# A change to a kernel

A Trainium2 kernel in Tile for eight cores. Each change is traced through the code before it is run; then its result is given, and at the end why.

## The inputs

From the reference program:

~~~python
kernel_name = 'mk_cond_resid_d4_seqx_r2_9fddeb'
~~~

The reference program's inputs, by name, type and shape, before any split over the cores:

~~~text
x: bfloat16 [4, 1024, 512]
cond_1024: bfloat16 [4, 512]
L1_cond_Wx: bfloat16 [512, 2048]
L1_cond_Wh: bfloat16 [512, 2048]
L1_cond_b: bfloat16 [2048]
L2_cond_W_f: bfloat16 [512, 512]
L2_cond_b_f: bfloat16 [512]
L2_cond_W_i: bfloat16 [512, 512]
L2_cond_b_i: bfloat16 [512]
L2_cond_W_h: bfloat16 [512, 512]
L2_cond_b_h: bfloat16 [512]
L3_cond_Wx: bfloat16 [512, 2048]
L3_cond_Wh: bfloat16 [512, 2048]
L3_cond_b: bfloat16 [2048]
~~~

## The kernel

This version passes the check below. Lines that stand in the diff are not repeated here, as marked.

~~~python
from concourse import mybir
import concourse.bass as bass
from concourse.masks import make_identity
from concourse.replica_groups import get_cc_xor_peer_info
ACT = mybir.ActivationFunctionType
OP = mybir.AluOpType
AX = mybir.AxisListType
BF = mybir.dt.bfloat16
# ... lines 9 to 15 stand in the diff
def input_shard_spec():
    return {}
def prefix_tree(eng, v, keep=lambda i: i):
    s = 1
    while s < 1024:
        a, c = v[:, 2 * s - 1::2 * s], v[:, s - 1::2 * s]
        keep(eng.tensor_tensor(out=a, in0=a, in1=c, op=OP.add))
        s *= 2
    s = 256
    while s >= 1:
        a, c = v[:, 3 * s - 1::2 * s], v[:, 2 * s - 1:1024 - s:2 * s]
        keep(eng.tensor_tensor(out=a, in0=a, in1=c, op=OP.add))
        s //= 2
def sequential(tc, ins, out):
    nc = tc.nc
    x, cond = ins["x"], ins["cond_1024"]
    with tc.sbuf_pool(name="seq", bufs=1) as sb, tc.psum_pool(name="seq_ps", bufs=2) as ps:
        ident = sb.tile([128, 128], BF, name="s_ident")
        make_identity(nc, ident[:])
        iota = sb.tile([128, 1024], F32, name="s_iota")
        nc.gpsimd.iota(iota[:], pattern=[[1, 1024]], base=0, channel_multiplier=0, allow_small_or_imprecise_dtypes=True)
        ones = sb.tile([128, 1024], F32, name="s_ones")
        nc.vector.memset(ones[:], 1.0)
        rows = sb.tile([128, 128], BF, name="s_rows")
        nc.vector.memset(rows[:], 0.0)
        nc.sync.dma_start(out=rows[0:16, :], in_=cond.rearrange("b (k p) -> (b k) p", p=128))
        nc.sync.dma_start(out=rows[16:32, :], in_=ins["L1_cond_b"].rearrange("(k p) -> k p", p=128))
        nc.sync.dma_start(out=rows[32:48, :], in_=ins["L3_cond_b"].rearrange("(k p) -> k p", p=128))
        for g, nm in enumerate(("L2_cond_b_f", "L2_cond_b_i", "L2_cond_b_h")):
            nc.sync.dma_start(out=rows[48 + 4 * g:52 + 4 * g, :], in_=ins[nm].rearrange("(k p) -> k p", p=128))
        vec = sb.tile([128, 64], F32, name="s_vec")
        pv = ps.tile([128, 1024], BF, name="s_pt")
        nc.tensor.transpose(pv[:, 0:128], rows[:], ident[:])
# ... lines 49 to 57 stand in the diff
                    nc.tensor.transpose(pt[:, t * 128:(t + 1) * 128], xs[:, t, k * 128:(k + 1) * 128], ident[:])
                ax = sb.tile([128, 1024], F32, name="s_f0")
                pi = sb.tile([128, 1024], F32, name="s_f1")
                cum = sb.tile([128, 1024], F32, name="s_f2")
                st = sb.tile([128, 4], F32, name="s_st")
                nc.scalar.activation(ax[:], pt[:], ACT.Abs, accum_out=st[:, 0:1])
                nc.vector.reciprocal(st[:, 0:1], st[:, 0:1])
                nc.vector.tensor_scalar(out=st[:, 0:1], in0=st[:, 0:1], scalar1=2.0, scalar2=None, op0=OP.mult)
                nc.scalar.activation(pi[:], ax[:], ACT.Exp, scale=st[:, 0:1], accum_out=st[:, 1:2])
# ... lines 67 to 76 stand in the diff
            nc.sync.dma_start(out=Wx[:], in_=ins[layer + "_cond_Wx"][:, :].rearrange("(k p) n -> p k n", p=128))
            nc.sync.dma_start(out=Wh[:], in_=ins[layer + "_cond_Wh"][:, :].rearrange("(k p) n -> p k n", p=128))
            h = sb.tile([128, 4, 4], BF, name="s_h")
            c = sb.tile([128, 4, 4], F32, name="s_c")
            nc.vector.tensor_copy(h[:], h0)
            nc.vector.memset(c[:], 0.0)
            with tc.For_i(0, 1024) as t:
                xt = sb.tile([128, 4, 4], BF, name="s_xt")
                nc.vector.tensor_copy(xt[:].unsqueeze(3), X[:, :, :, bass.ds(t, 1)])
                p = ps.tile([128, 16, 4], F32, name="s_pg")
                for M in range(16):
                    for k in range(4):
                        nc.tensor.matmul(p[:, M], Wx[:, k, M * 128:(M + 1) * 128], xt[:, k], start=(k == 0), stop=False)
                    for k in range(4):
                        nc.tensor.matmul(p[:, M], Wh[:, k, M * 128:(M + 1) * 128], h[:, k], start=False, stop=(k == 3))
                a = sb.tile([128, 16, 4], F32, name="s_a")
                nc.vector.tensor_tensor(out=a[:], in0=p[:], in1=bias.unsqueeze(2).to_broadcast([128, 16, 4]), op=OP.add)
                nc.scalar.activation(a[:, 0:12], a[:, 0:12], ACT.Sigmoid)
                nc.scalar.activation(a[:, 12:16], a[:, 12:16], ACT.Tanh)
                u = sb.tile([128, 4, 4], F32, name="s_u")
                nc.vector.tensor_tensor(out=u[:], in0=a[:, 0:4], in1=a[:, 12:16], op=OP.mult)
                nc.vector.tensor_tensor(out=c[:], in0=a[:, 4:8], in1=c[:], op=OP.mult)
                nc.vector.tensor_tensor(out=c[:], in0=c[:], in1=u[:], op=OP.add)
                nc.scalar.activation(u[:], c[:], ACT.Tanh)
                nc.vector.tensor_tensor(out=h[:], in0=a[:, 8:12], in1=u[:], op=OP.mult)
                nc.vector.tensor_tensor(out=X[:, :, :, bass.ds(t, 1)], in0=xt[:].unsqueeze(3), in1=h[:].unsqueeze(3), op=OP.add)
        lstm("L1", vec[:, 16:32])
        w2 = sb.tile([128, 4, 3, 512], BF, name="s_w2")
        for g, nm in enumerate(("L2_cond_W_f", "L2_cond_W_i", "L2_cond_W_h")):
            w2r = sb.tile([128, 4, 512], BF, name="s_w2r")
            nc.sync.dma_start(out=w2r[:], in_=ins[nm][:, :].rearrange("(m p) d -> p m d", p=128))
            for k in range(4):
                pt = ps.tile([128, 1024], BF, name="s_pt")
                for m in range(4):
                    nc.tensor.transpose(pt[:, m * 128:(m + 1) * 128], w2r[:, m, k * 128:(k + 1) * 128], ident[:])
                nc.vector.tensor_copy(w2[:, k, g], pt[:, 0:512])
# ... lines 113 to 119 stand in the diff
                n = sb.tile([128, 1024], F32, name="s_f2")
                s = sb.tile([128, 1024], F32, name="s_f3")
                for c in range(2):
                    sl = slice(c * 512, (c + 1) * 512)
# ... lines 124 to 130 stand in the diff
                nc.vector.tensor_tensor(out=f[:], in0=f[:], in1=s[:], op=OP.mult)
                nc.vector.tensor_tensor(out=i_[:], in0=i_[:], in1=s[:], op=OP.mult)
                nc.vector.tensor_tensor(out=n[:], in0=n[:], in1=i_[:], op=OP.mult)
                nc.vector.tensor_scalar(out=f[:], in0=f[:], scalar1=eps[:], scalar2=None, op0=OP.add)
                nc.vector.tensor_tensor_scan(out=s[:, ::-1], data0=f[:, ::-1], data1=ones[:], initial=1.0, op0=OP.mult, op1=OP.mult)
# ... lines 136 to 153 stand in the diff
    out = outs[0]
    pid = nc.partition_id()
    half = nc.snap(pid % 2)
    b = nc.snap(pid // 2)
    partner = nc.snap(b * 2 + (1 - half))
    groups = [list(range(8))]
    with tc.sbuf_pool(name="sb", bufs=1) as sb, tc.psum_pool(name="ps", bufs=8) as ps:
        def psum(shape, dt=F32):
            t = ps.tile([128, 1024 // (1 if dt == BF else 2)], dt, name="pst", tag="g")
            n = 1
            for s in shape[1:]:
                n *= s
            ap = t[:, 0:n]
            if len(shape) == 3:
                ap = ap.rearrange("p (a b) -> p a b", a=shape[1])
            return ap
        xd = sb.tile([128, 8, 256], BF, name="xd")
        xt = sb.tile([128, 4, 512], BF, name="xt")
        rows = sb.tile([128, 128], BF, name="rows")
        nc.sync.dma_start(
            out=xd[:],
            in_=x[bass.ds(b, 1), :, bass.ds(half * 256, 256)].rearrange("o (c p) d -> p (o c) d", p=128),
        )
        nc.sync.dma_start(
            out=xt[:],
            in_=x[bass.ds(b, 1), bass.ds(half * 512, 512), :].rearrange("o (c p) d -> p (o c) d", p=128),
        )
        nc.vector.memset(rows[:], 0.0)
        nc.sync.dma_start(out=rows[0:4, :], in_=cond[bass.ds(b, 1), :].rearrange("o (k p) -> (o k) p", p=128))
        nc.sync.dma_start(out=rows[4:6, :], in_=cond[bass.ds(b, 1), bass.ds(half * 256, 256)].rearrange("o (k p) -> (o k) p", p=128))
        nc.sync.dma_start(out=rows[6:22, :], in_=ins["L1_cond_b"].rearrange("(k p) -> k p", p=128))
        rows2 = sb.tile([128, 128], BF, name="rows2")
        nc.vector.memset(rows2[:], 0.0)
        W = {}
        for nm in ("L1_cond_Wx", "L1_cond_Wh"):
            W[nm] = sb.tile([128, 4, 2048], BF, name=nm, tag=nm[3:])
            nc.sync.dma_start(out=W[nm][:], in_=ins[nm][:, :].rearrange("(k p) n -> p k n", p=128))
            if nm == "L1_cond_Wx":
                nc.sync.dma_start(out=rows2[0:16, :], in_=ins["L3_cond_b"].rearrange("(k p) -> k p", p=128))
                for g, nm2 in enumerate(("L2_cond_b_f", "L2_cond_b_i", "L2_cond_b_h")):
                    nc.sync.dma_start(out=rows2[16 + 4 * g:20 + 4 * g, :], in_=ins[nm2].rearrange("(k p) -> k p", p=128))
                w2raw = sb.tile([128, 3, 4, 512], BF, name="w2raw", tag="w2raw")
                for g, nm2 in enumerate(("L2_cond_W_f", "L2_cond_W_i", "L2_cond_W_h")):
                    nc.sync.dma_start(out=w2raw[:, g], in_=ins[nm2][:, :].rearrange("(m p) d -> p m d", p=128))
        ident = sb.tile([128, 128], BF, name="ident")
        make_identity(nc, ident[:])
        iota = sb.tile([128, 1028], F32, name="iota", tag="h0")[:, 0:1024]
        nc.gpsimd.iota(iota, pattern=[[1, 1024]], base=0, channel_multiplier=0, allow_small_or_imprecise_dtypes=True)
        ones = sb.tile([128, 1024], F32, name="ones")
        nc.vector.memset(ones[:], 1.0)
        eps = sb.tile([128, 1], F32, name="eps")
        nc.vector.memset(eps[:], 1e-8)
        first8 = sb.tile([128, 8], F32, name="first8")
        nc.vector.memset(first8[:], 0.0)
# ... lines 208 to 214 stand in the diff
        c01 = sb.tile([128, 2], F32, name="c01")
        nc.vector.memset(c01[:, 0:1], 0.0)
        nc.vector.memset(c01[:, 1:2], 1.0)
        odd = sb.tile([128, 1], F32, name="odd")
        nc.vector.tensor_copy(odd[:], c01[:, bass.ds(half, 1)])
        even = sb.tile([128, 1], F32, name="even")
        nc.vector.tensor_scalar(out=even[:], in0=odd[:], scalar1=-1.0, scalar2=1.0, op0=OP.mult, op1=OP.add)
        NX = 2 * SWEEPS
        thr_in = sb.tile([128, 2], F32, name="thr_in")
        thr_all = sb.tile([128, 8, 2], F32, name="thr_all")
        l2_in = sb.tile([128, 8], F32, name="l2_in")
# ... lines 226 to 238 stand in the diff
            s1 = sb.tile([128, 2], F32, name="s1")
            sc = sb.tile([128, 2], F32, name="sc")
            Ssum = sb.tile([128, 2], F32, name="Ssum")
            idx = sb.tile([128, 2], F32, name="idx")
            keep = tc.keep_in_program_order
            def choose(j):
                v = pi[:, j]
                keep(nc.vector.tensor_scalar(out=cum[:, j], in0=v, scalar1=Ssum[:, j:j + 1], scalar2=0.001, op0=OP.mult, op1=OP.add))
                keep(nc.vector.tensor_scalar(out=v, in0=cum[:, j], scalar1=rv[:, j:j + 1], scalar2=0.0, op0=OP.is_le, op1=OP.add, accum_out=idx[:, j:j + 1]))
                keep(nc.vector.scalar_tensor_tensor(out=v, in0=iota, scalar=idx[:, j:j + 1], in1=ax[:, j], op0=OP.is_equal, op1=OP.mult, accum_out=thr_in[:, j:j + 1]))
            for j in (1, 0):
                pt = psum([128, 1024], BF)
                for t in range(8):
                    nc.tensor.transpose(pt[:, t * 128:(t + 1) * 128], xd[:, t, j * 128:(j + 1) * 128], ident[:])
                nc.scalar.activation(ax[:, j], pt, ACT.Abs, accum_out=s1[:, j:j + 1])
                nc.vector.reciprocal(sc[:, j:j + 1], s1[:, j:j + 1])
                nc.vector.tensor_scalar(out=sc[:, j:j + 1], in0=sc[:, j:j + 1], scalar1=2.0, scalar2=None, op0=OP.mult)
            pv = psum([128, 128], BF)
            nc.tensor.transpose(pv, rows[:], ident[:])
            vec = sb.tile([128, 32], F32, name="vec")
            nc.vector.tensor_copy(vec[:], pv[:, 0:32])
            h0 = vec[:, 0:4]
            rv = vec[:, 4:6]
            bias1 = vec[:, 6:22]
            base8 = sb.tile([128, 8], F32, name="base8")
            nc.vector.memset(base8[:], 0.0)
            nc.vector.tensor_scalar(out=base8[:, 0:4], in0=h0, scalar1=even[:], scalar2=None, op0=OP.mult)
            nc.scalar.activation(pi[:, 1], ax[:, 1], ACT.Exp, scale=sc[:, 1:2], accum_out=Ssum[:, 1:2])
            prefix_tree(nc.gpsimd, pi[:, 1], keep)
# ... lines 268 to 275 stand in the diff
            for k in range(4):
                pt = psum([128, 512], BF)
                for t in range(4):
                    nc.tensor.transpose(pt[:, t * 128:(t + 1) * 128], xt[:, t, k * 128:(k + 1) * 128], ident[:])
                nc.scalar.activation(xa[:, k], pt, ACT.Abs)
                nc.scalar.activation(xT[:, k], pt, ACT.Copy)
            pv = psum([128, 128], BF)
            nc.tensor.transpose(pv, rows2[:], ident[:])
            vec2 = sb.tile([128, 32], F32, name="vec2")
            nc.scalar.activation(vec2[:], pv[:, 0:32], ACT.Copy)
            bias3 = vec2[:, 0:16]
            bf_, bi_, bh_ = vec2[:, 16:20], vec2[:, 20:24], vec2[:, 24:28]
            w2 = sb.tile([128, 4, 3, 512], BF, name="w2")
            for g in range(3):
                for k in range(4):
                    pt = psum([128, 512], BF)
                    for m in range(4):
                        nc.tensor.transpose(pt[:, m * 128:(m + 1) * 128], w2raw[:, g, m, k * 128:(k + 1) * 128], ident[:])
                    nc.scalar.activation(w2[:, k, g], pt, ACT.Copy)
            cc.wait_inc(sems[NX], inc, acquire=[thr_all[:]])
# ... lines 296 to 303 stand in the diff
            xw = sb.tile([128, 16, 512], BF, name="xw")
# ... lines 305 to 326 stand in the diff
                        squares.pop(0)()
                    while changed:
# ... lines 329 to 390 stand in the diff
                            keep(nc.vector.scalar_tensor_tensor(
# ... lines 392 to 417 stand in the diff
                run_checks()
# ... lines 419 to 432 stand in the diff
                nc.vector.tensor_tensor(out=d[:, 8:9], in0=d[:, 8:9], in1=d[:, 11:12], op=OP.mult)
                nc.vector.tensor_tensor(out=okay[:], in0=d[:, 8:9], in1=d[:, 9:10], op=OP.mult)
            def load3(nm):
                W[nm] = sb.tile([128, 4, 2048], BF, name=nm, tag=nm[3:])
                nc.sync.dma_start(out=W[nm][:], in_=ins[nm][:, :].rearrange("(k p) n -> p k n", p=128))
            lstm(W["L1_cond_Wx"], W["L1_cond_Wh"], bias1, 0, chk[0])
            load3("L3_cond_Wx")
# ... lines 440 to 445 stand in the diff
                for k in range(4):
                    nc.tensor.matmul(p, w2[:, k, g, m * 128:(m + 1) * 128], X[:, k], start=(k == 0), stop=(k == 3))
                return p
            def l2tile(nm, tag):
                return sb.tile([128, 512], F32, name=nm, tag=tag, bufs=2)
            gs = sb.tile([128, 4, 512], F32, name="gs", tag="xTa")
            suf4 = sb.tile([128, 4, 512], F32, name="suf4", tag="w2raw")
            infos = {}
            for m in range(4):
                fgs[m], igs[m] = l2tile("fg", f"gate{m % 2}"), l2tile("ig", f"gate{2 + m % 2}")
                nc.scalar.activation(fgs[m][:], proj(0, m), ACT.Sigmoid, bias=bf_[:, m:m + 1])
                nc.scalar.activation(igs[m][:], proj(1, m), ACT.Sigmoid, bias=bi_[:, m:m + 1])
                if m == 0:
                    keep(nc.vector.scalar_tensor_tensor(out=gs[:, m], in0=fgs[m][:], scalar=eps[:], in1=igs[m][:], op0=OP.add, op1=OP.add))
                    keep(nc.vector.reciprocal(gs[:, m], gs[:, m]))
                else:
                    keep(nc.gpsimd.tensor_tensor(out=gs[:, m], in0=fgs[m][:], in1=igs[m][:], op=OP.add))
            def ratio(m):
                keep(nc.vector.tensor_tensor(out=fgs[m][:], in0=fgs[m][:], in1=gs[:, m], op=OP.mult))
                if m == 0:
                    keep(nc.vector.tensor_scalar(out=fgs[m][:], in0=fgs[m][:], scalar1=eps[:], scalar2=None, op0=OP.add))
                else:
                    nc.scalar.activation(fgs[m][:], fgs[m][:], ACT.Identity, bias=eps[:])
            def info(m):
                infos[m] = l2tile("info", "tch" if m % 2 else "u")
                keep(nc.vector.scalar_tensor_tensor(out=infos[m][:], in0=proj(2, m), scalar=bh_[:, m:m + 1], in1=igs[m][:], op0=OP.add, op1=OP.mult))
            def products(m, between=None):
                suf = suf4[:, m]
                keep(nc.vector.tensor_tensor_scan(out=suf[:, ::-1], data0=fgs[m][:, ::-1], data1=ones[:, 0:512], initial=1.0, op0=OP.mult, op1=OP.mult))
                keep(nc.vector.tensor_tensor_scan(out=Pc[:, m], data0=fgs[m][:], data1=ones[:, 0:512], initial=1.0, op0=OP.mult, op1=OP.mult))
                if between is not None:
                    between(m)
# ... lines 478 to 484 stand in the diff
            for m in range(1, 4):
                keep(nc.scalar.activation(gs[:, m], gs[:, m], ACT.Exp, scale=-1.0))
            ratio(0)
            products(0, info)
            for m in range(1, 4):
                info(m)
            for m in range(1, 4):
                ratio(m)
                sums(m - 1)
                products(m)
            inc = bcast(l2_all[:], l2_in[:], sems[NX + 1])
            sums(3)
            cc.wait_inc(sems[NX + 1], inc, acquire=[l2_all[:]])
            pq = sb.tile([128, 8], F32, name="pq")
            nc.vector.tensor_copy(pq[:].unsqueeze(1), l2_all[:, bass.ds(partner, 1), :])
            al = sb.tile([128, 4], F32, name="al")
            be = sb.tile([128, 4], F32, name="be")
            ga = sb.tile([128, 4], F32, name="ga")
            nc.vector.tensor_scalar(out=al[:], in0=pq[:, 0:4], scalar1=even[:], scalar2=odd[:], op0=OP.mult, op1=OP.add)
            nc.vector.scalar_tensor_tensor(out=be[:], in0=pq[:, 4:8], scalar=odd[:], in1=l2_in[:, 0:4], op0=OP.mult, op1=OP.mult)
            nc.vector.tensor_scalar(out=ga[:], in0=pq[:, 0:4], scalar1=odd[:], scalar2=even[:], op0=OP.mult, op1=OP.add)
            nc.vector.tensor_tensor(out=ga[:], in0=ga[:], in1=h0, op=OP.mult)
            for sl in (slice(384, 512), slice(0, 384)):
                for m in range(4):
                    nc.scalar.activation(Pc[:, m, sl], Pc[:, m, sl], ACT.Identity, scale=ga[:, m:m + 1], bias=be[:, m:m + 1])
# ... lines 510 to 541 stand in the diff
    with tc.If(redo > 0):
        sequential(tc, ins, out)
~~~

## The check

Each version is built for the chip and then run in the instruction-level simulator with its race detector on. The run must end, and the outputs must be finite and agree with the reference within bounds. A version can fail by a data race, a semaphore race, a deadlock, NaN or inf, wrong values, a read of memory that it has not written, or a refusal by the build. The simulator fills memory that was never written with NaN and refuses most reads of bytes that still belong to an earlier tile. Tile gives a tile its slot at its first write; tiles of one tag take their slots in the order in which the code first writes them, while other ready work may be reordered; a deadlock over slots is found when the kernel is built.

## Change 1, to the kernel above

~~~diff
--- before.py
+++ after.py
@@ -9,7 +9,9 @@
 F32 = mybir.dt.float32
 SWEEPS = 4
 T = 128
-NB = 4
+BLOCKS = ((0, 128), (128, 128), (256, 128), (384, 128))
+LAST_BLOCKS = ((0, 64), (64, 64), (128, 128), (256, 128), (384, 128))
+NL = len(LAST_BLOCKS)
 POOL, SP = mybir.EngineType.Pool, mybir.EngineType.SP
 CHIP_ARMS = 128
 GATES = (0, 3, 1, 2)
@@ -49,9 +51,13 @@
         nc.vector.tensor_copy(vec[:], pv[:, 0:64])
         h0 = vec[:, 0:16].rearrange("p (b k) -> p k b", k=4)
         X = sb.tile([128, 4, 4, 1024], BF, name="s_X")
-        for b in range(4):
+        def batch(k, b):
+            return X[:, k, bass.ds(b, 1), :].rearrange("p o t -> p (o t)")
+        with tc.For_i(0, 4) as b:
             xs = sb.tile([128, 8, 512], BF, name="s_xs")
-            nc.sync.dma_start(out=xs[:], in_=x[b].rearrange("(c p) d -> p c d", p=128))
+            nc.sync.dma_start(out=xs[:], in_=x[bass.ds(b, 1)].rearrange("o (c p) d -> p (o c) d", p=128))
+            rv = sb.tile([128, 4], F32, name="s_rv")
+            nc.vector.tensor_copy(rv[:], vec[:, bass.ds(b * 4, 4)])
             for k in range(4):
                 pt = ps.tile([128, 1024], BF, name="s_pt")
                 for t in range(8):
@@ -67,10 +73,10 @@
                 nc.vector.reciprocal(st[:, 1:2], st[:, 1:2])
                 prefix_tree(nc.vector, pi[:])
                 nc.vector.tensor_scalar(out=cum[:], in0=pi[:], scalar1=st[:, 1:2], scalar2=0.001, op0=OP.mult, op1=OP.add)
-                nc.vector.tensor_scalar(out=pi[:], in0=cum[:], scalar1=vec[:, b * 4 + k:b * 4 + k + 1], scalar2=0.0, op0=OP.is_le, op1=OP.add, accum_out=st[:, 2:3])
+                nc.vector.tensor_scalar(out=pi[:], in0=cum[:], scalar1=rv[:, k:k + 1], scalar2=0.0, op0=OP.is_le, op1=OP.add, accum_out=st[:, 2:3])
                 nc.vector.scalar_tensor_tensor(out=pi[:], in0=iota[:], scalar=st[:, 2:3], in1=ax[:], op0=OP.is_equal, op1=OP.mult, accum_out=st[:, 3:4])
                 nc.vector.tensor_scalar(out=ax[:], in0=ax[:], scalar1=st[:, 3:4], scalar2=1.0, op0=OP.is_ge, op1=OP.add)
-                nc.vector.tensor_tensor(out=X[:, k, b], in0=pt[:], in1=ax[:], op=OP.mult)
+                nc.vector.tensor_tensor(out=batch(k, b), in0=pt[:], in1=ax[:], op=OP.mult)
         def lstm(layer, bias):
             Wx = sb.tile([128, 4, 2048], BF, name="s_Wx")
             Wh = sb.tile([128, 4, 2048], BF, name="s_Wh")
@@ -113,7 +119,12 @@
         eps = sb.tile([128, 1], F32, name="s_eps")
         nc.vector.memset(eps[:], 1e-8)
         hid = sb.tile([128, 4, 1024], F32, name="s_hid")
-        for b in range(4):
+        with tc.For_i(0, 4) as b:
+            xb = sb.tile([128, 4, 1024], BF, name="s_xb")
+            hb = sb.tile([128, 4], F32, name="s_rv")
+            nc.vector.tensor_copy(hb[:], vec[:, bass.ds(b * 4, 4)])
+            for k in range(4):
+                nc.vector.tensor_copy(xb[:, k], batch(k, b))
             for m in range(4):
                 f = sb.tile([128, 1024], F32, name="s_f0")
                 i_ = sb.tile([128, 1024], F32, name="s_f1")
@@ -124,7 +135,7 @@
                     for g in range(3):
                         p = ps.tile([128, 512], F32, name="s_p2")
                         for k in range(4):
-                            nc.tensor.matmul(p[:], w2[:, k, g, m * 128:(m + 1) * 128], X[:, k, b, sl], start=(k == 0), stop=(k == 3))
+                            nc.tensor.matmul(p[:], w2[:, k, g, m * 128:(m + 1) * 128], xb[:, k, sl], start=(k == 0), stop=(k == 3))
                         nc.scalar.activation((f, i_, n)[g][:, sl], p[:], ACT.Identity if g == 2 else ACT.Sigmoid, bias=vec[:, 48 + 4 * g + m:49 + 4 * g + m])
                 nc.vector.scalar_tensor_tensor(out=s[:], in0=f[:], scalar=eps[:], in1=i_[:], op0=OP.add, op1=OP.add)
                 nc.vector.reciprocal(s[:], s[:])
@@ -136,18 +147,21 @@
                 nc.vector.tensor_tensor(out=n[:], in0=n[:], in1=s[:], op=OP.mult)
                 nc.vector.tensor_tensor_scan(out=s[:], data0=ones[:], data1=n[:], initial=0.0, op0=OP.mult, op1=OP.add)
                 nc.vector.tensor_tensor_scan(out=i_[:], data0=f[:], data1=ones[:], initial=1.0, op0=OP.mult, op1=OP.mult)
-                nc.vector.scalar_tensor_tensor(out=hid[:, m], in0=i_[:], scalar=vec[:, b * 4 + m:b * 4 + m + 1], in1=s[:], op0=OP.mult, op1=OP.add)
+                nc.vector.scalar_tensor_tensor(out=hid[:, m], in0=i_[:], scalar=hb[:, m:m + 1], in1=s[:], op0=OP.mult, op1=OP.add)
             for m in range(4):
-                nc.vector.tensor_tensor(out=X[:, m, b], in0=X[:, m, b], in1=hid[:, m], op=OP.add)
+                nc.vector.tensor_tensor(out=batch(m, b), in0=xb[:, m], in1=hid[:, m], op=OP.add)
         lstm("L3", vec[:, 32:48])
-        for b in range(4):
+        with tc.For_i(0, 4) as b:
             xs = sb.tile([128, 8, 512], BF, name="s_xs")
+            xb = sb.tile([128, 4, 1024], BF, name="s_xb")
+            for k in range(4):
+                nc.vector.tensor_copy(xb[:, k], batch(k, b))
             for t in range(8):
                 pt = ps.tile([128, 1024], BF, name="s_pt")
                 for k in range(4):
-                    nc.tensor.transpose(pt[:, k * 128:(k + 1) * 128], X[:, k, b, t * 128:(t + 1) * 128], ident[:])
+                    nc.tensor.transpose(pt[:, k * 128:(k + 1) * 128], xb[:, k, t * 128:(t + 1) * 128], ident[:])
                 nc.scalar.activation(xs[:, t], pt[:, 0:512], ACT.Copy)
-            nc.sync.dma_start(out=out[b].rearrange("(c p) d -> p c d", p=128), in_=xs[:])
+            nc.sync.dma_start(out=out[bass.ds(b, 1)].rearrange("o (c p) d -> p (o c) d", p=128), in_=xs[:])
 def kernel(tc, ins, outs):
     nc = tc.nc
     x, cond = ins["x"], ins["cond_1024"]
@@ -208,7 +222,9 @@
         nc.vector.memset(first8[:, 0:1], 1.0)
         is0 = sb.tile([128, 1], F32, name="is0")
         nc.vector.tensor_copy(is0[:], first8[:, bass.ds(pid, 1)])
-        chk = [sb.tile([128, 16], F32, name=f"chk{i}") for i in range(2)]
+        chk = [sb.tile([128, 3 * NL + 2], F32, name=f"chk{i}") for i in range(2)]
+        for t in chk:
+            nc.vector.memset(t[:], 0.0)
         okay = [sb.tile([128, 1], F32, name=f"okay{i}") for i in range(2)]
         ok_all = sb.tile([128, 8, 1], F32, name="ok_all")
         bad = sb.tile([128, 1], mybir.dt.int32, name="bad")
@@ -226,13 +242,18 @@
         l2_all = sb.tile([128, 8, 8], F32, name="l2_all")
         bnd_in = sb.tile([128, NX, 8], F32, name="bnd_in")
         bnd_all = [sb.tile([128, 8, 8], F32, name=f"bnd_all{i}") for i in range(NX)]
-        osb = [sb.tile([128, 512], BF, name=f"osb{i}") for i in range(NB)]
-        oall = [sb.tile([128, 7, 512], BF, name=f"oall{i}") for i in range(NB)]
-        shared = [thr_all[:], l2_all[:], ok_all[:]] + [t[:] for t in oall] + [t[:] for t in bnd_all]
-        with tc.collective(replica_groups=groups, shared_outs=shared, sems=NX + 3 + NB) as cc:
+        osb = [sb.tile([128, 512], BF, name=f"osb{i}") for i in range(NL)]
+        obuf = [sb.tile([128, 7, 512], BF, name=f"oall{i}") for i in range(4)]
+        oall = [obuf[0][0:64], obuf[0][64:128]] + [t[:] for t in obuf[1:]]
+        shared = [thr_all[:], l2_all[:], ok_all[:]] + [t[:] for t in obuf] + [t[:] for t in bnd_all]
+        with tc.collective(replica_groups=groups, shared_outs=shared, sems=NX + 3 + NL) as cc:
             sems = list(cc.sems)
             def bcast(dst, src, sem):
                 return cc.remote_dma_broadcast_einops(dst, src, remote_sem=sem, repeat="R p f -> S p R f")
+            def warm(n, src):
+                p = psum([128, 512])
+                for _ in range(n):
+                    nc.tensor.matmul(p, ident[:], src, start=True, stop=True)
             ax = sb.tile([128, 2, 1024], F32, name="ax", tag="big0")
             pi = sb.tile([128, 2, 1024], F32, name="pi", tag="big1")
             cum = sb.tile([128, 2056], F32, name="cum", tag="c0")[:, 0:2048].rearrange("p (a b) -> p a b", a=2)
@@ -268,8 +289,11 @@
             nc.scalar.activation(pi[:, 0], ax[:, 0], ACT.Exp, scale=sc[:, 0:1], accum_out=Ssum[:, 0:1])
             keep(nc.vector.reciprocal(Ssum[:], Ssum[:]))
             prefix_tree(nc.vector, pi[:, 0], keep)
-            choose(0)
-            choose(1)
+            for j in range(2):
+                choose(j)
+                spare = sb.tile([128, 512], BF, name="spare", tag="dh", bufs=2)
+                nc.scalar.activation(spare[:], pi[:, j, 0:512], ACT.Copy)
+                warm(9 if j == 0 else 4, spare[:])
             inc = bcast(thr_all[:], thr_in[:], sems[NX])
             xTa = sb.tile([128, 8, 512], BF, name="xTa", tag="xTa")
             xT, xa = xTa[:, 0:4], xTa[:, 4:8]
@@ -296,8 +320,8 @@
             thr = sb.tile([128, 4], F32, name="thr")
             nc.vector.tensor_copy(thr[:].rearrange("p (a b) -> p a b", a=2), thr_all[:, bass.ds(b * 2, 2), :])
             X = sb.tile([128, 4, 512], BF, name="X")
-            for B in reversed(range(NB)):
-                sl = slice(B * T, (B + 1) * T)
+            for lo, n in reversed(BLOCKS):
+                sl = slice(lo, lo + n)
                 for k in range(4):
                     nc.vector.tensor_scalar(out=xa[:, k, sl], in0=xa[:, k, sl], scalar1=thr[:, k:k + 1], scalar2=1.0, op0=OP.is_ge, op1=OP.add)
                 nc.vector.tensor_tensor(out=X[:, :, sl], in0=xT[:, :, sl], in1=xa[:, :, sl], op=OP.mult)
@@ -305,22 +329,22 @@
             hbuf = [sb.tile([128, 4, 514], BF, name=f"h{i}", tag=f"h{i}") for i in range(2)]
             cbuf = [sb.tile([128, 4, 514], F32, name=f"c{i}", tag=f"c{i}") for i in range(2)]
             def lstm(Wx, Wh, bias, x0, stats, finish=None):
-                todo, changed, squares = [], [], []
-                def change(sweep, B):
+                todo, changed, squares, done = [], [], [], []
+                def change(sweep, B, lo, n):
                     hp, hn = hbuf[(sweep + 1) % 2], hbuf[sweep % 2]
-                    sl = slice(B * T + 2, B * T + 2 + T)
-                    dh = sb.tile([128, 4, T], BF, name="dh", bufs=2)
-                    tail = sweep == SWEEPS and B < 2
-                    keep((nc.vector if tail else nc.gpsimd).tensor_tensor(out=dh[:], in0=hn[:, :, sl], in1=hp[:, :, sl], op=OP.subtract))
-                    col = 4 * (sweep - SWEEPS + 1) + B
+                    sl = slice(lo + 2, lo + 2 + n)
+                    dh = sb.tile([128, 4, T], BF, name="dh", bufs=2)[:, :, 0:n]
+                    tail = sweep == SWEEPS and B < 3
+                    keep((nc.vector if tail else nc.gpsimd).tensor_tensor(out=dh, in0=hn[:, :, sl], in1=hp[:, :, sl], op=OP.subtract))
+                    col = NL * (sweep - SWEEPS + 1) + B
                     def square():
-                        sq = sb.tile([128, 4, T], BF, name="sq", bufs=2)
+                        sq = sb.tile([128, 4, T], BF, name="sq", bufs=2)[:, :, 0:n]
                         if tail:
-                            keep(nc.vector.scalar_tensor_tensor(out=sq[:], in0=dh[:], scalar=1.0, in1=dh[:], op0=OP.mult, op1=OP.mult, accum_out=stats[:, col:col + 1]))
+                            keep(nc.vector.scalar_tensor_tensor(out=sq, in0=dh, scalar=1.0, in1=dh, op0=OP.mult, op1=OP.mult, accum_out=stats[:, col:col + 1]))
                         else:
-                            keep(nc.scalar.activation(sq[:], dh[:], ACT.Square, accum_out=stats[:, col:col + 1]))
+                            keep(nc.scalar.activation(sq, dh, ACT.Square, accum_out=stats[:, col:col + 1]))
                         if sweep < SWEEPS:
-                            keep(nc.scalar.activation(sq[:], hn[:, :, sl], ACT.Square, accum_out=stats[:, 8 + B:9 + B]))
+                            keep(nc.scalar.activation(sq, hn[:, :, sl], ACT.Square, accum_out=stats[:, 2 * NL + B:2 * NL + B + 1]))
                     squares.append(square)
                 def run_checks():
                     while squares:
@@ -329,62 +353,61 @@
                         change(*changed.pop(0))
                 def ends_changed():
                     cp, cn = cbuf[(SWEEPS + 1) % 2], cbuf[SWEEPS % 2]
-                    ends = slice(T + 1, NB * T + 2, T)
-                    dc = sb.tile([128, 4, NB], F32, name="dc", bufs=2)
+                    ends = slice(T + 1, 514, T)
+                    dc = sb.tile([128, 4, 4], F32, name="dc", bufs=2)
                     keep(nc.vector.tensor_tensor(out=dc[:], in0=cn[:, :, ends], in1=cp[:, :, ends], op=OP.subtract))
-                    keep(nc.vector.scalar_tensor_tensor(out=dc[:], in0=dc[:], scalar=1.0, in1=dc[:], op0=OP.mult, op1=OP.mult, accum_out=stats[:, 12:13]))
-                    keep(nc.vector.scalar_tensor_tensor(out=dc[:], in0=cn[:, :, ends], scalar=1.0, in1=cn[:, :, ends], op0=OP.mult, op1=OP.mult, accum_out=stats[:, 13:14]))
-                def gate(sweep, B, g):
+                    keep(nc.vector.scalar_tensor_tensor(out=dc[:], in0=dc[:], scalar=1.0, in1=dc[:], op0=OP.mult, op1=OP.mult, accum_out=stats[:, 3 * NL:3 * NL + 1]))
+                    keep(nc.vector.scalar_tensor_tensor(out=dc[:], in0=cn[:, :, ends], scalar=1.0, in1=cn[:, :, ends], op0=OP.mult, op1=OP.mult, accum_out=stats[:, 3 * NL + 1:3 * NL + 2]))
+                def gate(sweep, B, lo, n, g):
                     hp = hbuf[(sweep + 1) % 2]
-                    lo = B * T
                     last = sweep == SWEEPS
-                    on_pe = last and (g in (1, 2) or B == 0)
-                    p = psum([128, 4, T])
-                    gtile = sb.tile([128, 4, T], BF, name=f"gate{g}", bufs=2)
+                    on_pe = last and (g in (1, 2) or B < 2)
+                    p = psum([128, 4, n])
+                    gtile = sb.tile([128, 4, T], BF, name=f"gate{g}", bufs=2)[:, :, 0:n]
                     for m in range(4):
                         M = g * 4 + m
                         if on_pe:
-                            nc.tensor.matmul(p[:, m], ident[:], xw[:, M, lo:lo + T], start=True, stop=False)
+                            nc.tensor.matmul(p[:, m], ident[:], xw[:, M, lo:lo + n], start=True, stop=False)
                         for k in range(4):
                             if sweep == 0:
-                                nc.tensor.matmul(p[:, m], Wx[:, k, M * 128:(M + 1) * 128], X[:, k, lo:lo + T], start=(k == 0), stop=(k == 3))
+                                nc.tensor.matmul(p[:, m], Wx[:, k, M * 128:(M + 1) * 128], X[:, k, lo:lo + n], start=(k == 0), stop=(k == 3))
                             else:
-                                nc.tensor.matmul(p[:, m], Wh[:, k, M * 128:(M + 1) * 128], hp[:, k, lo + 1:lo + 1 + T], start=(k == 0 and not on_pe), stop=(k == 3))
-                    xws = xw[:, g * 4:g * 4 + 4, lo:lo + T]
+                                nc.tensor.matmul(p[:, m], Wh[:, k, M * 128:(M + 1) * 128], hp[:, k, lo + 1:lo + 1 + n], start=(k == 0 and not on_pe), stop=(k == 3))
+                    xws = xw[:, g * 4:g * 4 + 4, lo:lo + n]
                     fn = ACT.Tanh if g == 3 else ACT.Sigmoid
                     if sweep == 0:
-                        keep(nc.vector.tensor_tensor(out=xws, in0=p, in1=bias[:, g * 4:g * 4 + 4].unsqueeze(2).to_broadcast([128, 4, T]), op=OP.add))
-                        keep(nc.scalar.activation(gtile[:], xws, fn))
+                        keep(nc.vector.tensor_tensor(out=xws, in0=p, in1=bias[:, g * 4:g * 4 + 4].unsqueeze(2).to_broadcast([128, 4, n]), op=OP.add))
+                        keep(nc.scalar.activation(gtile, xws, fn))
                     else:
                         if not on_pe:
                             keep(nc.vector.tensor_tensor(out=p, in0=p, in1=xws, op=OP.add))
-                        keep(nc.scalar.activation(gtile[:], p, fn))
+                        keep(nc.scalar.activation(gtile, p, fn))
                     return gtile
-                def update(sweep, B, u, f, o):
+                def update(sweep, B, lo, n, u, f, o):
                     hn = hbuf[sweep % 2]
                     cp, cn = cbuf[(sweep + 1) % 2], cbuf[sweep % 2]
-                    lo = B * T
                     last = sweep == SWEEPS
                     for m in range(4):
                         init = cp[:, m, lo + 1:lo + 2] if sweep > 0 else 0.0
-                        keep(nc.vector.tensor_tensor_scan(out=cn[:, m, lo + 2:lo + 2 + T], data0=f[:, m], data1=u[:, m], initial=init, op0=OP.mult, op1=OP.add))
-                    tch = sb.tile([128, 4, T], BF, name="tch", bufs=2)
-                    keep(nc.scalar.activation(tch[:], cn[:, :, lo + 2:lo + 2 + T], ACT.Tanh))
-                    keep((nc.vector if last else nc.gpsimd).tensor_tensor(out=hn[:, :, lo + 2:lo + 2 + T], in0=o[:], in1=tch[:], op=OP.mult))
-                    if B == NB - 1 and not last:
+                        keep(nc.vector.tensor_tensor_scan(out=cn[:, m, lo + 2:lo + 2 + n], data0=f[:, m], data1=u[:, m], initial=init, op0=OP.mult, op1=OP.add))
+                    tch = sb.tile([128, 4, T], BF, name="tch", bufs=2)[:, :, 0:n]
+                    keep(nc.scalar.activation(tch, cn[:, :, lo + 2:lo + 2 + n], ACT.Tanh))
+                    keep((nc.vector if last else nc.gpsimd).tensor_tensor(out=hn[:, :, lo + 2:lo + 2 + n], in0=o, in1=tch, op=OP.mult))
+                    if lo + n == 512 and not last:
                         xi = x0 + sweep
                         keep(nc.gpsimd.tensor_copy(bnd_in[:, xi, 0:4].unsqueeze(2), hn[:, :, 513:514]))
                         keep(nc.gpsimd.tensor_copy(bnd_in[:, xi, 4:8].unsqueeze(2), cn[:, :, 513:514]))
                         bcast(bnd_all[xi][:], bnd_in[:, xi], sems[xi])
                     if last:
-                        sl = slice(lo, lo + T)
-                        keep(nc.vector.tensor_tensor(out=X[:, :, sl], in0=X[:, :, sl], in1=hn[:, :, lo + 2:lo + 2 + T], op=OP.add))
+                        sl = slice(lo, lo + n)
+                        keep(nc.vector.tensor_tensor(out=X[:, :, sl], in0=X[:, :, sl], in1=hn[:, :, lo + 2:lo + 2 + n], op=OP.add))
                     if sweep >= SWEEPS - 1:
-                        changed.append((sweep, B))
+                        changed.append((sweep, B, lo, n))
                 for sweep in range(SWEEPS + 1):
                     hp, cp = hbuf[(sweep + 1) % 2], cbuf[(sweep + 1) % 2]
-                    for B in reversed(range(NB)):
-                        if sweep > 0 and B == 2:
+                    last = sweep == SWEEPS
+                    for B, (lo, n) in reversed(list(enumerate(LAST_BLOCKS if last else BLOCKS))):
+                        if sweep > 0 and lo == 256:
                             xi = x0 + sweep - 1
                             cc.wait_inc(sems[xi], 16, acquire=[bnd_all[xi][:]])
                             st = sb.tile([128, 8], F32, name="st", bufs=2)
@@ -392,26 +415,29 @@
                                 out=st[:].unsqueeze(1), in0=bnd_all[xi][:, bass.ds(partner, 1), :], scalar=odd[:], in1=base8[:].unsqueeze(1), op0=OP.mult, op1=OP.add))
                             keep(nc.vector.tensor_copy(hp[:, :, 1:2], st[:, 0:4].unsqueeze(2)))
                             keep(nc.vector.tensor_copy(cp[:, :, 1:2], st[:, 4:8].unsqueeze(2)))
-                        last = sweep == SWEEPS
-                        i_ = gate(sweep, B, 0)
-                        g_ = gate(sweep, B, 3)
-                        if last and B == 0:
+                        i_ = gate(sweep, B, lo, n, 0)
+                        g_ = gate(sweep, B, lo, n, 3)
+                        if last and B < 2:
                             todo.pop()()
-                        u = sb.tile([128, 4, T], BF, name="u", bufs=2)
-                        eng = nc.vector if sweep == SWEEPS and B == 0 else nc.gpsimd
-                        keep(eng.tensor_tensor(out=u[:], in0=i_[:], in1=g_[:], op=OP.mult))
+                        u = sb.tile([128, 4, T], BF, name="u", bufs=2)[:, :, 0:n]
+                        eng = nc.vector if last and B < 2 else nc.gpsimd
+                        keep(eng.tensor_tensor(out=u, in0=i_, in1=g_, op=OP.mult))
                         if todo:
                             todo.pop()()
-                        f_ = gate(sweep, B, 1)
-                        o_ = gate(sweep, B, 2)
-                        if not (last and B == 0):
+                        while done:
+                            finish(done.pop())
+                        f_ = gate(sweep, B, lo, n, 1)
+                        o_ = gate(sweep, B, lo, n, 2)
+                        if not (last and B < 2):
                             run_checks()
                         else:
                             while squares:
                                 squares.pop(0)()
-                        todo.append(lambda a=(sweep, B, u, f_, o_): update(*a))
-                        if last and finish is not None and B < NB - 1:
-                            finish(B + 1)
+                        todo.append(lambda a=(sweep, B, lo, n, u, f_, o_): update(*a))
+                        if last and finish is not None and B < NL - 1:
+                            done.append(B + 1)
+                if finish is not None:
+                    finish(done.pop())
                 todo.pop()()
                 if finish is not None:
                     finish(0)
@@ -419,14 +445,15 @@
                 ends_changed()
                 run_checks()
             def converged(stats, okay):
-                p = psum([128, 16])
-                nc.tensor.matmul(p[:, 0:14], ones[:, 0:128], stats[:, 0:14], start=True, stop=True)
+                nl = 3 * NL
+                p = psum([128, 20])
+                nc.tensor.matmul(p[:, 0:nl + 2], ones[:, 0:128], stats[:, 0:nl + 2], start=True, stop=True)
                 d = sb.tile([128, 16], F32, name="d", bufs=2)
-                nc.vector.tensor_reduce(out=d[:, 0:3], in_=p[:, 0:12].rearrange("p (a b) -> p a b", a=3), axis=AX.X, op=OP.add)
-                nc.vector.tensor_copy(d[:, 3:5], p[:, 12:14])
-                D3, D4, H4, DC, C = (d[:, i:i + 1] for i in range(5))
-                nc.vector.scalar_tensor_tensor(out=d[:, 8:9], in0=H4, scalar=2.0 ** -14, in1=D4, op0=OP.mult, op1=OP.is_ge)
-                nc.vector.scalar_tensor_tensor(out=d[:, 9:10], in0=H4, scalar=2.0 ** -16, in1=D4, op0=OP.mult, op1=OP.is_ge)
+                nc.vector.tensor_reduce(out=d[:, 0:3], in_=p[:, 0:nl].rearrange("p (a b) -> p a b", a=3), axis=AX.X, op=OP.add)
+                nc.vector.tensor_copy(d[:, 3:5], p[:, nl:nl + 2])
+                D3, D4, H3, DC, C = (d[:, i:i + 1] for i in range(5))
+                nc.vector.scalar_tensor_tensor(out=d[:, 8:9], in0=H3, scalar=2.0 ** -14, in1=D4, op0=OP.mult, op1=OP.is_ge)
+                nc.vector.scalar_tensor_tensor(out=d[:, 9:10], in0=H3, scalar=2.0 ** -16, in1=D4, op0=OP.mult, op1=OP.is_ge)
                 nc.vector.scalar_tensor_tensor(out=d[:, 10:11], in0=D3, scalar=0.25, in1=D4, op0=OP.mult, op1=OP.is_ge)
                 nc.vector.scalar_tensor_tensor(out=d[:, 11:12], in0=C, scalar=2.0 ** -12, in1=DC, op0=OP.mult, op1=OP.is_ge)
                 nc.vector.tensor_tensor(out=d[:, 9:10], in0=d[:, 9:10], in1=d[:, 10:11], op=OP.max)
@@ -440,6 +467,7 @@
             load3("L3_cond_Wh")
             Q = sb.tile([128, 4, 512], F32, name="Q", tag="big0")
             Pc = sb.tile([128, 4, 512], F32, name="Pc", tag="big1")
+            warm(8, xw[:, 0])
             fgs, igs = {}, {}
             def proj(g, m):
                 p = psum([128, 512])
@@ -478,7 +506,10 @@
                 keep(nc.gpsimd.tensor_tensor(out=infos[m][:], in0=infos[m][:], in1=gs[:, m], op=OP.mult))
                 keep(nc.gpsimd.tensor_tensor(out=infos[m][:], in0=suf, in1=infos[m][:], op=OP.mult))
                 nc.gpsimd.tensor_copy(l2_in[:, m:m + 1], suf[:, 0:1])
-                nc.scalar.activation(suf, infos[m][:], ACT.Copy, accum_out=l2_in[:, 4 + m:5 + m])
+                spare = sb.tile([128, 512], BF, name="spare", tag="dh", bufs=2)
+                keep(nc.scalar.activation(spare[:], infos[m][:], ACT.Copy, accum_out=l2_in[:, 4 + m:5 + m]))
+                if m >= 2:
+                    warm(8 if m == 2 else 6, spare[:])
             def sums(m):
                 keep(nc.vector.tensor_tensor_scan(out=Q[:, m], data0=ones[:, 0:512], data1=infos[m][:], initial=0.0, op0=OP.mult, op1=OP.add))
             keep(nc.scalar.activation(gs[:, 1:4], gs[:, 1:4], ACT.Ln, bias=eps[:]))
@@ -510,32 +541,34 @@
                     nc.vector.scalar_tensor_tensor(out=Q[:, m, sl], in0=Q[:, m, sl], scalar=al[:, m:m + 1], in1=X[:, m, sl], op0=OP.mult, op1=OP.add)
                     nc.vector.tensor_tensor(out=X[:, m, sl], in0=Q[:, m, sl], in1=Pc[:, m, sl], op=OP.add)
             def finish(B):
+                lo, n = LAST_BLOCKS[B]
                 pt = psum([128, 512], BF)
                 for k in range(4):
-                    nc.tensor.transpose(pt[:, k * 128:(k + 1) * 128], X[:, k, B * T:(B + 1) * T], ident[:])
-                nc.scalar.activation(osb[B][:], pt, ACT.Copy)
+                    nc.tensor.transpose(pt[0:n, k * 128:(k + 1) * 128], X[:, k, lo:lo + n], ident[:])
+                mine, every = osb[B][0:n], oall[B]
+                nc.scalar.activation(mine, pt[0:n], ACT.Copy)
                 sem = sems[NX + 2 + B]
-                rows_out = out.rearrange("b (h c p) d -> p (b h) c d", h=2, c=NB)[:, :, B, :]
+                rows_out = out.rearrange("b (h r) d -> r (b h) d", h=2)[lo:lo + n]
                 for arm in tc.SwitchCoreId([POOL, SP], n=CHIP_ARMS):
                     rank = arm.logical % 8
                     if rank == 0:
-                        cc.wait_entry_barrier(synchronizes=[oall[B][:]])
-                        nc.sync.dma_start(out=rows_out[:, 0], in_=osb[B][:])
+                        cc.wait_entry_barrier(synchronizes=[every])
+                        nc.sync.dma_start(out=rows_out[:, 0], in_=mine)
                         inc = sum(bin(get_cc_xor_peer_info(arm.logical + q, xor_bit=q).peer_dma_mask).count("1") for q in range(1, 8))
-                        cc.wait_inc(sem, inc, acquire=[oall[B][:]])
-                        nc.sync.dma_start(out=rows_out[:, 1:8], in_=oall[B][:])
+                        cc.wait_inc(sem, inc, acquire=[every])
+                        nc.sync.dma_start(out=rows_out[:, 1:8], in_=every)
                     else:
                         to = get_cc_xor_peer_info(arm.logical, xor_bit=rank)
                         cc.remote_dma(
-                            oall[B][:, rank - 1], osb[B][:], remote_sem=sem,
+                            every[:, rank - 1], mine, remote_sem=sem,
                             pid=to.peer_pid, routing_id=to.peer_routing_id, dma_engine_mask=to.peer_dma_mask,
                         )
             converged(chk[0], okay[0])
             lstm(W["L3_cond_Wx"], W["L3_cond_Wh"], bias3, SWEEPS, chk[1], finish)
             converged(chk[1], okay[1])
             nc.vector.tensor_tensor(out=okay[1][:], in0=okay[0][:], in1=okay[1][:], op=OP.mult)
-            inc = bcast(ok_all[:], okay[1][:], sems[NX + 2 + NB])
-            cc.wait_inc(sems[NX + 2 + NB], inc, acquire=[ok_all[:]])
+            inc = bcast(ok_all[:], okay[1][:], sems[NX + 2 + NL])
+            cc.wait_inc(sems[NX + 2 + NL], inc, acquire=[ok_all[:]])
             nc.vector.tensor_reduce(out=okay[0][:], in_=ok_all[:].rearrange("p a b -> p b a"), axis=AX.X, op=OP.min)
             nc.vector.scalar_tensor_tensor(out=bad[:], in0=okay[0][:], scalar=0.5, in1=is0[:], op0=OP.is_lt, op1=OP.mult)
             redo = nc.values_load(bad[0:1, 0:1], min_val=0, max_val=1)
~~~

### Trace

1. The diff, in order.
 - Constants: `NB` gives way to `BLOCKS` (four of 128) and `LAST_BLOCKS` (64, 64, 128, 128, 128), with `NL` = 5.
 - `sequential`: batch loops become `For_i`, with new tiles `s_rv` and `s_xb` and a dynamic view `batch(k, b)`.
 - `chk`: now [128, 17], memset to zero.
 - Outputs: five `osb`; four `obuf` with five views; `NX + 3 + NL` = 16 semaphores.
 - `warm`: spare matmuls on PSUM tag `g`; `spare` tiles take tag `dh`, bufs=2.
 - `lstm`: takes lo, n; the last sweep runs five blocks; `done` delays `finish`; the deferral conditions become `B < 2` and the vector-tail condition `B < 3`.
 - `converged`: the column ranges move.
 - `products`: the accumulating copy writes `spare` in place of `suf`.
 - `finish`: 64- or 128-row pieces.

2. `sequential`. `rv[:, k:k + 1]` and `hb[:, m:m + 1]` are copied from `vec[:, bass.ds(b * 4, 4)]`, which gives columns 0-3 on the first trip and 12-15 on the last, matching the former `b * 4 + k`. `xb` is filled for all four k before the matmuls and transposes read it. `batch` yields [128, 1024] at each b. The new tile `s_xb` takes 8 KiB per partition and sits in a pool that opens only under `tc.If(redo > 0)`, after the main pools close. The largest tiles there (X 32 KiB, Wx and Wh 32, w2 12, four f tiles 16, hid 16, xs 8, iota and ones 8) stay well below the roughly 208 KiB that the Trainium skill's SBUF page gives as usable.

3. Statistics. Sweep 3 writes column `5*(3-4+1)+B` = 0..3, sweep 4 writes 5..9, and the sweep-3 norm writes 10..13. Columns 4 and 14 have no block, and `nc.vector.memset(t[:], 0.0)` supplies their zeros. Columns 15 and 16 come from `ends_changed`. `p[:, 0:15]` with a=3 gives three groups of five. The slice `ends = slice(129, 514, 128)` picks 129, 257, 385, 513, four columns for `dc[128, 4, 4]`. No column is read unwritten.

4. Gates with n = 64. `psum([128, 4, 64])` has 256 fp32 columns inside one bank. Each m closes with `stop=(k == 3)` before the next m starts, so a start that clears the whole bank's bits touches no open group. Each of the gate, `u` and `tch` slices is written over 0:n and read over 0:n. `hp[:, k, lo+1:lo+1+n]` at lo = 64 reads 65..128, all written by sweep 3's block lo = 0 (2..129).

5. Boundary wait. The block test is now `lo == 256`, once per sweep in either list, so each `sems[xi]` is waited once per sweep. The broadcast is sent at `lo + n == 512` of sweeps 0..3, also once. The counts match.

6. The `todo` and `done` queues in the last sweep, by hand.
 - B=4: pops update(3,0), appends update(4,4).
 - B=3: pops update(4,4); appends (4,3); done = [4].
 - B=2: pops update(4,3); finish(4); done = [3].
 - B=1: the early pop runs update(4,2); finish(3); done = [2].
 - B=0: the early pop runs update(4,1); finish(2); done = [1].
 - After the loop: finish(1), update(4,0), finish(0).
 Each finish follows the X addition of its own block. For L1 `done` stays empty because its append needs `finish is not None`.

7. The `changed` and `squares` queues, same trips. Every update with sweep ≥ 3 does `changed.append(...)`. `run_checks` first empties `squares`, then runs `while changed: change(*changed.pop(0))`. Each `change` writes a new `dh` and only queues the reading `square`.
 - B=4: update(3,0) was queued; `run_checks` takes it.
 - B=3: change(4,4).
 - B=2: square(4,4), then change(4,3).
 - B=1: `if not (last and B < 2)` is false, so only square(4,3) runs; changed = [(4,2)].
 - B=0: again only squares, of which there are none; changed = [(4,2), (4,1)].
 - After the loop: update(4,0); changed holds three entries.
 The tail then runs `run_checks()`, `ends_changed()`, `run_checks()`.

8. Do three entries fit tag `dh`? The first tail `run_checks` finds `squares` empty and calls `change` three times. Three tiles `sb.tile([128, 4, T], BF, name="dh", bufs=2)` are written in a row: dh(4,2), dh(4,1), dh(4,0). Their readers, the three squares, are traced only by the second `run_checks`, after `ends_changed`. The third first-write needs a slot, and both are held by dh(4,2) and dh(4,1), whose last reads are squares traced later.

9. Could the scheduler move square(4,2) ahead of the third subtraction? `tail = sweep == SWEEPS and B < 3` is true for B = 2, 1 and 0. All three subtractions are then `nc.vector.tensor_tensor`, and all three squares `nc.vector.scalar_tensor_tensor`, each wrapped in `keep`, which is `tc.keep_in_program_order`. On one engine, kept in program order, square(4,2) stands after the three instructions of `ends_changed`, which stand after the third subtraction. The third subtraction waits for the slot; the slot waits for square(4,2); square(4,2) waits for the third subtraction. That is a cycle, met already in the L1 call.

10. Did the former counts avoid it? With four blocks and the deferral only at `last and B == 0`, B=1 still ran `run_checks`, taking update(4,2). Only (4,1) and (4,0) remained: two tiles for two slots. The extra deferred block makes the third. The 64-column slices do not help, since each tile keeps the full shape and one slot.

11. Remaining places. `spare` in `choose` and `products` has 512 BF elements, the size of `dh`. Its only reader, `warm` where called, follows at once, so it holds no slot across later writers. `warm` reads `xw[:, 0]` after sweep 0 wrote it; `ident` and `spare` are both BF, and its PSUM tile has no later reader. In `finish`, `pt[0:64]` receives the transpose of a [128, 64] slice. `oall[1]` is partitions 64:128 of `obuf[0]`, disjoint from `oall[0]`, with its own semaphore; `rows_out` takes rows lo:lo+n for all eight (b, h). In `products`, `infos[m]` is still read by `sums` after the copy.

12. Weighing. Every other place traced closes. The slot cycle on tag `dh` does not depend on timing: three kept vector writes precede the first kept vector read, with two slots. The forecast is a deadlock over slots, found when the kernel is built, at the tail of the L1 `lstm`.

Verdict before the run: it deadlocks (chance of passing: 4 in 100).

### Result

The version deadlocked.

~~~text
concourse.bass_interp.DeadlockException: Deadlock detected!
Tile dh_2484 (needed by I-2485, InstTensorTensor from kernel.py::338) is waiting for a slot of tag 'dh' (without tag= or offset=, a tile's tag is its name) of pool 'sb' (bufs=2); all of that tag's slots are held by dh_2480, dh_2482.
If the tiles on a line above must be live at the same time, raise bufs= for their tag or give some of them another tag.
Core 0, ins I-2487, InstTensorTensor from kernel.py::358 deadlocked waiting for instruction I-2485, InstTensorTensor from kernel.py::338 to start in instruction I-2487
Core 0, ins I-2488, InstTensorScalarPtr from kernel.py::359 deadlocked waiting for instruction I-2487, InstTensorTensor from kernel.py::358 to complete in instruction I-2488
Core 0, ins I-2489, InstTensorScalarPtr from kernel.py::360 deadlocked waiting for instruction I-2488, InstTensorScalarPtr from kernel.py::359 to complete in instruction I-2489
Core 0, ins I-2491, InstTensorScalarPtr from kernel.py::343 deadlocked waiting for instruction I-2489, InstTensorScalarPtr from kernel.py::360 to start in instruction I-2491
Core 0, ins I-2493, InstTensorScalarPtr from kernel.py::343 deadlocked waiting for instruction I-2491, InstTensorScalarPtr from kernel.py::343 to start in instruction I-2493
Core 0, ins I-2495, InstTensorScalarPtr from kernel.py::343 deadlocked waiting for instruction I-2485, InstTensorTensor from kernel.py::338 to complete in instruction I-2495
Core 0, ins I-2495, InstTensorScalarPtr from kernel.py::343 deadlocked waiting for instruction I-2493, InstTensorScalarPtr from kernel.py::343 to start in instruction I-2495
Core 0, ins I-2527, InstTensorScalarPtr from kernel.py::487 deadlocked waiting for instruction I-2495, InstTensorScalarPtr from kernel.py::343 to start in instruction I-2527
Core 0, ins I-2528, InstReciprocal from kernel.py::488 deadlocked waiting for instruction I-2527, InstTensorScalarPtr from kernel.py::487 to complete in instruction I-2528
[cut]
~~~

## Trying a fix

Steps 8 and 9 found it: dh_2484 is the third tile, dh_2480 and dh_2482 the slot holders, I-2485 the third subtraction. I-2487 to I-2489 are `ends_changed`, I-2491 the first square. `run_checks` must trace a square before a third `change`; that needs no further buffer.

~~~diff
--- before.py
+++ after.py
@@ -351,4 +351,6 @@
                         squares.pop(0)()
                     while changed:
+                        if len(squares) == 2:
+                            squares.pop(0)()
                         change(*changed.pop(0))
                 def ends_changed():
~~~

The tail now traces the subtractions of (4,2) and (4,1), the square of (4,2), then the subtraction of (4,0), so its slot is free in time; the other two squares follow `ends_changed`. Other calls enter the loop with at most one entry and stay unchanged. No space or count changes. The risk is a second fault that the deadlock hid, in the split output buffer, the delayed `finish` or the dynamic loops of `sequential`. Chance of passing: 77 in 100.

The patched version passed the check.

The run confirms that one square traced before the third `change` ends the slot deadlock, and that the outputs pass the simulator's check; the patched version was not run on a chip. For the check the patch cures the fault without another buffer. It gives up only the grouping of the three tail subtractions ahead of all squares. Both `lstm` calls share the helper, and the code shows no other place to mend.

## Why change 1 failed

The deciding rule is that a slot returns only after its tile's last access, here the read by its square. The message together with the code's program order shows it: `keep` holds the tail's squares, as Vector instructions, behind the Vector subtractions that the code issues earlier, so the scheduler cannot bring a reader forward to free a slot.

Before the change, deferral only at block 0 left two entries for the tail, as many as tag `dh` has slots.

On a chip. The build stops while the instructions are being ordered, so no program exists and nothing reaches a chip.

The trace in hindsight. Steps 7 to 9 decided it and hold: the entries left in `changed`, the slots of tag `dh`, and readers kept behind `ends_changed`. Step 10's recount of the former version holds too.

The stop came before any run, so the failing version's `warm` matmuls, 64-row outputs and redo loops were not tested by it. The patched version keeps them and passed, but no run tested any of them alone, and nothing printed shows whether the redo branch was taken.

Step 9's placing of the cycle in the L1 call holds as well: the message has I-2527 and I-2528 waiting behind I-2495, and their lines 487 and 488 are, by the diff's hunk headers, the add into `gs` and its reciprocal, which the code issues after the L1 call and before the L3 call.

To carry over. When a change adds a block to a loop that defers work, or lets more of its blocks defer, count the entries left for the tail, and compare the tiles first-written there before their in-order readers with the tag's `bufs`.
